# A change to a kernel

A Trainium2 kernel in Tile for eight cores. Each change is traced through the code before it is run; then its result is given, and at the end why.

## The inputs

From the reference program:

~~~python
kernel_name = 'mk_xattn_ffn_d1_seqx_r4_f18d63'
~~~

The reference program's inputs, by name, type and shape, before any split over the cores:

~~~text
x: bfloat16 [32, 112, 256]
ctx_1024: bfloat16 [32, 375, 256]
L0_xattn_ln_l_w: bfloat16 [256]
L0_xattn_ln_l_b: bfloat16 [256]
L0_xattn_ln_c_w: bfloat16 [256]
L0_xattn_ln_c_b: bfloat16 [256]
L0_xattn_Wq: bfloat16 [256, 1024]
L0_xattn_Wkv: bfloat16 [256, 2048]
L0_xattn_Wo: bfloat16 [1024, 256]
L0_xattn_bo: bfloat16 [256]
L0_ffn_w1_w: bfloat16 [1024, 256]
L0_ffn_w1_s: bfloat16 [1024]
L0_ffn_w2_w: bfloat16 [1024, 256]
L0_ffn_w2_s: bfloat16 [1024]
L0_ffn_h1_w: bfloat16 [1024, 1024]
L0_ffn_h1_s: bfloat16 [1024]
L0_ffn_h2_w: bfloat16 [1024, 1024]
L0_ffn_h2_s: bfloat16 [1024]
L0_ffn_w3_w: bfloat16 [256, 1024]
L0_ffn_w3_s: bfloat16 [256]
~~~

## The kernel

This version passes the check below.

~~~python
import concourse.bass as bass
import concourse.tile as tile
from concourse import mybir
from concourse.masks import make_identity
BF = mybir.dt.bfloat16
F32 = mybir.dt.float32
ACT = mybir.ActivationFunctionType
ALU = mybir.AluOpType
PSUM = bass.MemoryType.PSUM
NB = 4
N = 112
S = 375
SP_ = 125
D = 256
H = 16
DH = 64
INNER = 1024
HID = 1024
EPS = 1e-5
CLIP = 11.0
NWARM = 44
GROUPS = [list(range(8))]
ORDER = (
    15, 27, 32, 37, 57, 22, 42, 46, 61, 71, 52, 77, 67, 92, 0, 82, 115, 7, 87, 122,
    13, 95, 105, 101, 135, 112, 125, 141, 132, 145, 460, 490, 466, 470, 496, 167, 476, 157, 151, 1020,
    172, 162, 510, 177, 540, 1052, 516, 183, 1027, 480, 520, 1032, 530, 547, 526, 188, 537, 550, 1037, 487,
    1041, 1057, 560, 1046, 1078, 192, 262, 1100, 201, 2514, 207, 257, 566, 590, 1107, 453, 580, 1132, 596, 1112,
    196, 448, 587, 2519, 556, 443, 1062, 1137, 570, 1066, 267, 1143, 500, 252, 1118, 576, 458, 272, 506, 2572,
    214, 278, 1071, 1180, 2567, 1121, 1082, 1126, 1187, 283, 1089, 1146, 2582, 288, 1151, 1157, 2577, 301, 228, 2524,
    1162, 296, 362, 293, 347, 240, 1192, 218, 352, 230, 1198, 357, 246, 223, 2529, 367, 1201, 1090, 1212, 373,
    1206, 1217, 600, 236, 1097, 1260, 606, 1222, 2587, 1238, 2534, 1226, 640, 2592, 1231, 630, 378, 1292, 646, 1297,
    610, 636, 1267, 309, 1303, 381, 660, 2603, 617, 670, 620, 397, 676, 1242, 650, 1169, 386, 627, 666, 657,
    391, 1272, 2613, 680, 1249, 2607, 700, 311, 710, 317, 706, 687, 690, 2539, 1340, 717, 323, 696, 1170, 1372,
    1278, 740, 2598, 1377, 1281, 790, 1177, 1250, 746, 2544, 1286, 797, 325, 1306, 1257, 760, 1383, 331, 1317, 810,
    1347, 335, 1352, 2618, 816, 2549, 800, 2622, 766, 1420, 1311, 1357, 807, 341, 780, 1322, 730, 786, 1427, 2628,
    750, 1361, 1329, 1432, 720, 1366, 757, 770, 1386, 1397, 1452, 1391, 404, 1457, 1438, 2637, 2643, 1500, 1441, 1402,
    1446, 2632, 1409, 776, 1532, 736, 1537, 726, 1478, 1330, 1507, 406, 2554, 412, 820, 1543, 1512, 1463, 850, 417,
    1466, 840, 1517, 1337, 826, 1580, 1471, 857, 2304, 1410, 1521, 1587, 420, 846, 1482, 880, 1557, 426, 1592, 1489,
    900, 887, 906, 1598, 2648, 1417, 1526, 1612, 1546, 2559, 950, 1617, 2305, 956, 2652, 1551, 1622, 920, 1601, 2312,
    1490, 2564, 1562, 926, 1638, 430, 2317, 1606, 2322, 940, 1497, 436, 890, 2328, 947, 1660, 896, 2662, 1569, 1626,
    910, 2333, 1692, 830, 916, 1697, 2338, 860, 1631, 1667, 870, 836, 1703, 1672, 2698, 2340, 930, 1642, 2346, 1678,
    2682, 1740, 2693, 1649, 867, 1681, 2703, 937, 1686, 2730, 1772, 1706, 2673, 1777, 1711, 1747, 2736, 1783, 2678, 1722,
    876, 2747, 2668, 2705, 1752, 1717, 1758, 1570, 1729, 2658, 1761, 1650, 2711, 1577, 1766, 2715, 2722, 1786, 1657, 1820,
    1798, 1791, 2727, 2350, 1827, 2740, 2688, 2356, 1832, 1730, 2752, 960, 980, 1837, 1802, 1841, 1737, 2360, 1809, 966,
    1877, 1852, 1846, 970, 2367, 986, 2755, 2372, 2377, 2760, 1857, 2383, 2765, 977, 1900, 2388, 2770, 1863, 1932, 1810,
    1866, 2392, 1000, 2777, 1871, 2395, 1817, 2780, 2401, 1006, 1882, 2785, 1937, 1889, 2830, 1907, 1943, 2790, 1912, 2836,
    2805, 1918, 2847, 2840, 1921, 2795, 2852, 1926, 1980, 1958, 1946, 2012, 1951, 2017, 2801, 1962, 2811, 2023, 2815, 1987,
    1969, 1992, 1890, 2822, 2060, 1997, 2827, 2001, 990, 2067, 2006, 2855, 2038, 2072, 996, 2880, 2092, 2026, 2885, 2077,
    2097, 2031, 2860, 1897, 2103, 2865, 2081, 2042, 2870, 2086, 2117, 2049, 1970, 2106, 2877, 2890, 2111, 1977, 2895, 2122,
    2140, 2409, 2901, 1010, 2906, 2172, 2147, 2129, 2152, 2050, 2177, 2157, 1017, 2220, 2057, 2410, 2252, 2227, 2130, 2182,
    2257, 2161, 3000, 2232, 2166, 2975, 2262, 2417, 2186, 2238, 3005, 2198, 2422, 2191, 2427, 2137, 2910, 2241, 2980, 2202,
    2246, 2985, 2277, 2433, 2209, 2266, 2935, 2438, 2271, 2990, 2443, 2915, 2996, 2282, 2920, 2289, 2925, 3010, 2931, 3015,
    2940, 3021, 2945, 3026, 2950, 2445, 2210, 2956, 2452, 2290, 2961, 2217, 3040, 2297, 3030, 3046, 3057, 2455, 3037, 3050,
    2461, 3065, 3062, 3075, 3071, 2465, 3082, 3087, 2965, 2472, 2477, 2482, 3090, 2972, 2488, 3095, 3100, 2493, 3105, 3115,
    2497, 3111, 3120, 2500, 3125, 2507, 3130, 3363, 3368, 3200, 3388, 3136, 3225, 3206, 3394, 3165, 3231, 3217, 3170, 3242,
    3175, 3374, 3396, 3140, 3145, 3210, 3404, 3376, 3235, 3222, 3180, 3247, 3150, 3384, 3186, 3155, 3275, 3161, 3280, 3285,
    3290, 3250, 3296, 3255, 3260, 3265, 3190, 3271, 3300, 3197, 3305, 3408, 3310, 3414, 3325, 3330, 3335, 3340, 3416, 3315,
    3346, 3424, 3321, 3350, 3357, 3428, 3448, 3434, 3454, 3436, 3456, 3444, 3464,
)
def input_shard_spec():
    b = (("core_a", "core_b", "hbm"), None, None)
    return {"x": b, "ctx_1024": b}
class Res:
    def __init__(self, cap):
        self.cap, self.allocs = cap, []
class Tok:
    def __init__(self, res):
        self.res, self.users, self.left, self.end, self.idx, self.tile = res, 0, 0, 0, None, None
class Step:
    def __init__(self, engs, fn, prio, deps, acq, use, lat, ready):
        self.engs, self.fn, self.prio, self.deps = engs, fn, prio, deps
        self.acq, self.use, self.lat, self.ready = acq, use, lat, ready
        self.end = None
class Sched:
    ENGINES = ("PE", "ACT", "DVE", "POOL", "SP")
    def __init__(self):
        self.steps = []
    def add(self, engs, fn, prio, deps=(), acq=(), use=(), lat=None, ready=0):
        s = Step(engs, fn, prio, [d for d in deps if d is not None], list(acq), list(use), lat, ready)
        for t in set(s.acq + s.use):
            t.users += 1
            t.left += 1
        self.steps.append(s)
        return s
    def run(self):
        assert sorted(o // 5 for o in ORDER) == list(range(len(self.steps)))
        for o in ORDER:
            s, e = self.steps[o // 5], self.ENGINES[o % 5]
            assert e in s.engs
            for k in s.acq:
                k.idx = len(k.res.allocs) % k.res.cap
                k.res.allocs.append(k)
            s.fn(e)
PR = {
    "ln": -120, "tr": -1510, "q": -780, "k": -3250, "v": 4040, "v2": 7980,
    "qk": 6380, "mx": -410, "clip": 1540, "pv": -2870, "xb": 5700, "w": -1000,
    "ch0": -1170, "ch1": -10110, "ch2": -2290, "ch3": -880, "sc": 5680, "f1": -1200,
    "f1e": -4470, "h1": 2920, "h1e": 3690, "exc": 6729, "h2": 19380, "h2e": -6990,
}
def mmc(cols):
    return 0.5128 * cols
def kernel(tc, ins, outs):
    nc = tc.nc
    x, ctx = ins["x"], ins["ctx_1024"]
    Wq, Wkv, Wo = ins["L0_xattn_Wq"], ins["L0_xattn_Wkv"], ins["L0_xattn_Wo"]
    out = outs[0]
    V, A, G, P = nc.vector, nc.scalar, nc.gpsimd, nc.tensor
    with (
        tc.tile_pool(name="const", bufs=1) as cp,
        tc.tile_pool(name="ps_proj", bufs=4, space=PSUM) as pproj,
        tc.tile_pool(name="ps_s", bufs=2, space=PSUM) as pss,
    ):
        def bufs(n, shape, dt, name):
            return [cp.tile(shape, dt, name=f"{name}{i}") for i in range(n)]
        ctx_sb = bufs(NB, [SP_, 3, D], BF, "ctx")
        x_sb = cp.tile([N, NB, D], BF, name="x_sb")
        wq = cp.tile([128, 2, INNER], BF, name="wq")
        wkv = cp.tile([128, 2, 2 * INNER], BF, name="wkv")
        wo = cp.tile([128, 8, D], BF, name="wo")
        vec_sb = cp.tile([8, 128], BF, name="vec_sb")
        s_bc = bufs(4, [128, HID], BF, "s_bc")
        bo_bc = cp.tile([N, D], BF, name="bo_bc")
        s3_bc = cp.tile([128, D], BF, name="s3_bc")
        ident = cp.tile([128, 128], BF, name="ident")
        nhalf = cp.tile([128, 4], F32, name="nhalf")
        vec = cp.tile([128, 8], F32, name="vec")
        NPB = 4
        vaug = bufs(2, [128, 3, H, DH + 1], BF, "vaug")
        pbuf = bufs(NPB, [N, 4, 384], BF, "pbuf")
        ptb = bufs(NPB, [128, 12 * N + 16], BF, "ptb")
        w1T = cp.tile([128, 2, HID], BF, name="w1T")
        w2T = cp.tile([128, 2, HID], BF, name="w2T")
        h1T = cp.tile([128, 8, HID], BF, name="h1T")
        h2T = cp.tile([128, 8, HID], BF, name="h2T")
        w3T = cp.tile([128, 8, D], BF, name="w3T")
        cz = bufs(2, [128, 4, D], BF, "cz")
        cT = bufs(2, [128, 2, S], BF, "cT")
        kT = bufs(2, [128, 8, S], BF, "kT")
        qT = cp.tile([128, 8, NB, 128], BF, name="qT")
        xb = cp.tile([N, NB, D], F32, name="xb")
        x1 = cp.tile([N, NB, D], F32, name="x1")
        zT = cp.tile([128, 2, NB, N], BF, name="zT")
        NSC = 5
        scl = bufs(NSC, [N, 2, S + 1], F32, "scl")
        mx = bufs(NSC, [N, 2], F32, "mx")
        bias = bufs(NSC, [N, 2], F32, "bias")
        osb = bufs(2, [N, INNER], BF, "osb")
        oT = bufs(2, [128, 8, N], BF, "oT")
        rcs = bufs(2, [N, 4], F32, "rc")
        wk_v = Wkv[:, :].rearrange("(k p) o -> p k o", p=128)
        wq_v = Wq[:, :].rearrange("(k p) o -> p k o", p=128)
        HI = INNER // 2
        def load_ctx(b):
            nc.sync.dma_start(out=ctx_sb[b][:], in_=ctx[b].rearrange("(p j) d -> p j d", j=3))
        load_ctx(0)
        A.dma_start(out=x_sb[:, 0:1, :], in_=x[0:1, :, :].rearrange("b n d -> n b d"))
        rows = {}
        r = 0
        for nm in ["L0_xattn_ln_c_w", "L0_xattn_ln_c_b", "L0_xattn_ln_l_w", "L0_xattn_ln_l_b"]:
            A.dma_start(out=vec_sb[r:r + 2, :], in_=ins[nm][:].rearrange("(r p) -> r p", p=128))
            rows[nm] = r
            r += 2
        nc.sync.dma_start(out=wkv[:, :, 0:HI], in_=wk_v[:, :, 0:HI])
        nc.sync.dma_start(out=wq[:, :, 0:HI], in_=wq_v[:, :, 0:HI])
        nc.sync.dma_start(out=wkv[:, :, HI:INNER], in_=wk_v[:, :, HI:INNER])
        nc.sync.dma_start(out=wq[:, :, HI:], in_=wq_v[:, :, HI:])
        nc.sync.dma_start(out=wkv[:, :, INNER:INNER + HI], in_=wk_v[:, :, INNER:INNER + HI])
        load_ctx(1)
        nc.sync.dma_start(out=x_sb[:, 1:, :], in_=x[1:, :, :].rearrange("b n d -> n b d"))
        nc.sync.dma_start(out=wkv[:, :, INNER + HI:], in_=wk_v[:, :, INNER + HI:])
        load_ctx(2)
        load_ctx(3)
        nc.sync.dma_start(out=bo_bc[:], in_=ins["L0_xattn_bo"][:].unsqueeze(0).to_broadcast([N, D]))
        nc.sync.dma_start(out=wo[:], in_=Wo[:, :].rearrange("(j p) o -> p j o", p=128))
        for k, nm in enumerate(["L0_ffn_w1_s", "L0_ffn_w2_s", "L0_ffn_h1_s", "L0_ffn_h2_s"]):
            nc.sync.dma_start(out=s_bc[k][:], in_=ins[nm][:].unsqueeze(0).to_broadcast([128, HID]))
        nc.sync.dma_start(out=s3_bc[:], in_=ins["L0_ffn_w3_s"][:].unsqueeze(0).to_broadcast([128, D]))
        def col(nm, k):
            return vec[:, rows[nm] + k:rows[nm] + k + 1]
        make_identity(nc, ident[:])
        G.memset(nhalf[:], -0.5)
        sc = Sched()
        R_pj, R_sps = Res(4), Res(2)
        def alloc(tok, pool, shape, dt, name):
            tok.tile = pool.tile(shape, dt, name=name)
            return tok.tile
        def pj(tok, dt=F32):
            return alloc(tok, pproj, [128, 512 if dt == F32 else 1024], dt, "pj")
        def copy(e, o, i):
            A.copy(o, i) if e == "ACT" else V.tensor_copy(o, i)
        nln = [0]
        etab = cp.tile([128, 1], F32, name="etab")
        G.memset(etab[:], 0.0)
        def layernorm(parts, deps, prio, hold=None, act=False):
            i = nln[0]
            nln[0] += 1
            nt = sum(len(p[0]) for p in parts)
            rws = max(p[2] for p in parts)
            st = cp.tile([128, nt, 6], F32, name=f"st{i}")
            mv = cp.tile([128, nt, 2], F32, name=f"mv{i}")
            ve = cp.tile([128, nt], F32, name=f"ve{i}")
            rs = cp.tile([128, nt], F32, name=f"rs{i}")
            nm = cp.tile([128, nt], F32, name=f"nm{i}")
            if len(parts) > 1:
                G.memset(ve[:], 1.0)
                G.memset(mv[:], 0.0)
            idx, s1, j0 = [], [], 0
            for src, dst, r, mul, add, engs, ready, tok in parts:
                for j in range(len(src)):
                    s1.append(sc.add({"DVE": 335}, lambda e, j=j, j0=j0, src=src, r=r: V.bn_stats(st[:r, j0 + j, :], src[j]), prio, deps, ready=ready))
                idx.append(j0)
                j0 += len(src)
            def aggr(e):
                for p, j0 in zip(parts, idx):
                    for j in range(len(p[0])):
                        V.bn_aggr(mv[:p[2], j0 + j, :], st[:p[2], j0 + j, :])
            def root(e):
                for p, j0 in zip(parts, idx):
                    r, n = p[2], len(p[0])
                    G.tensor_scalar(ve[:r, j0:j0 + n], mv[:r, j0:j0 + n, 1], p[3], p[4], ALU.mult, ALU.add)
                G.tensor_tensor(rs[:rws, :], ve[:rws, :], nhalf[:rws, :nt], ALU.pow)
            def aggr1(e, p=None, j0=0):
                r, n = p[2], len(p[0])
                for j in range(n):
                    V.bn_aggr(mv[:r, j0 + j, :], st[:r, j0 + j, :])
                V.tensor_scalar(ve[:r, j0:j0 + n], mv[:r, j0:j0 + n, 1], p[3], p[4], ALU.mult, ALU.add)
            def sqrt(e, r, n, j0):
                A.activation(ve[:r, j0:j0 + n], ve[:r, j0:j0 + n], ACT.Sqrt)
            def recip(e, r, n, j0):
                V.reciprocal(rs[:r, j0:j0 + n], ve[:r, j0:j0 + n])
            need_nm = [set(p[5]) != {"DVE"} for p in parts]
            def negm(e):
                G.tensor_scalar(nm[:rws, :], mv[:rws, :, 0], -1.0, None, ALU.mult)
                G.tensor_tensor(nm[:rws, :], nm[:rws, :], rs[:rws, :], ALU.mult)
            if act:
                s3, prev = [], None
                for n, (p, j0) in enumerate(zip(parts, idx)):
                    r, w = p[2], len(p[0])
                    pr = prio - 50 + 25 * n
                    a = sc.add({"DVE": 75 * w + 70}, lambda e, p=p, j0=j0: aggr1(e, p, j0), pr, s1[j0:j0 + w])
                    prev = sc.add({"ACT": 200}, lambda e, r=r, w=w, j0=j0: sqrt(e, r, w, j0), pr, [a, prev], ready=1400)
                    s3.append(sc.add({"DVE": 75}, lambda e, r=r, w=w, j0=j0: recip(e, r, w, j0), pr, [prev]))
                sc.add({"ACT": 1500}, lambda e: A.activation(etab[:], etab[:], ACT.Exp), prio - 4000, [prev])
            else:
                s2 = sc.add({"DVE": 75 * nt + 60}, aggr, prio, s1)
                s3 = sc.add({"POOL": 750 + 80 * nt + 153 * len(parts)}, root, prio, [s2])
                sn = sc.add({"POOL": 330}, negm, prio, [s3]) if any(need_nm) else s3
            out_steps = []
            for (src, dst, r, mul, add, engs, ready, tok), j0, need in zip(parts, idx, need_nm):
                n = len(src)
                s4 = s3[len(out_steps)] if act else sn if need else s3
                res = []
                more = []
                if hold and out_steps:
                    more = [out_steps[0][0]]
                for j in range(n):
                    def ap(e, j=j, c=j0 + j, src=src, dst=dst, r=r):
                        if e == "DVE":
                            V.tensor_scalar(dst(j), src[j], mv[:r, c, 0:1], rs[:r, c:c + 1], ALU.subtract, ALU.mult)
                        elif e == "ACT":
                            A.activation(dst(j), src[j], ACT.Identity, scale=rs[:r, c:c + 1], bias=nm[:r, c:c + 1])
                        else:
                            G.tensor_scalar(dst(j), src[j], rs[:r, c:c + 1], nm[:r, c:c + 1], ALU.mult, ALU.add)
                    res.append(sc.add(dict(engs), ap, prio, [s4] + more + (res[:1] if tok else []), acq=[tok] if tok and j == 0 else (),
                                      use={t for t in (tok, hold) if t}))
                out_steps.append(res)
            return out_steps
        def vec_t(dst, src, n):
            tok = Tok(R_pj)
            a = sc.add({"PE": 60}, lambda e: P.transpose(pj(tok, BF)[:, 0:n], src[:], ident[0:n, 0:n]), -900 if n == 8 else 900,
                       ready=5000 if n == 8 else 14000, acq=[tok])
            return sc.add({"DVE": 80}, lambda e: V.tensor_copy(dst[:], tok.tile[:, 0:n]), -900 if n == 8 else 900, [a], use=[tok])
        s_vec = vec_t(vec, vec_sb, 8)
        def memsets(e):
            G.memset(qT[:, :, :, N:].rearrange("p m b n -> p (m b) n"), 0.0)
            for t in vaug:
                G.memset(t[:, :, :, DH:DH + 1], 1.0)
            for t in pbuf:
                G.memset(t[:, :, S:384], 0.0)
            for t in ptb:
                G.memset(t[:, 12 * N:], 0.0)
        s_mem = sc.add({"POOL": 1500}, memsets, -500, ready=6500)
        t_warm = Tok(R_pj)
        def warm(e):
            w = pj(t_warm)[:, 0:128]
            for _ in range(NWARM):
                P.matmul(w, lhsT=ident[:], rhs=ident[:], start=True, stop=True)
        sc.add({"PE": 4500}, warm, -3000, ready=1200, acq=[t_warm])
        R_cz, R_cT, R_kT, R_va = Res(2), Res(2), Res(2), Res(2)
        t_cT = [Tok(R_cT) for _ in range(NB)]
        t_kT = [Tok(R_kT) for _ in range(NB)]
        t_va = [Tok(R_va) for _ in range(NB)]
        ctx_ready = [2700, 9500, 12000, 13000]
        x_ready = [3200, 10000, 10000, 10000]
        czT = bufs(2, [128, 8, 128], BF, "czT")
        lTb = bufs(2, [128, 2, N], BF, "lT")
        R_lT, R_czT = Res(2), Res(2)
        for t in cz:
            G.memset(t[96:, :, :], 0.0)
        s_cT, s_q = [], {}
        for b in range(NB):
            pr, prt = (b * 800 + PR["ln"], b * 800 + PR["tr"]) if b else (-1000, -750)
            t_lT, t_cz, t_czT = Tok(R_lT), Tok(R_cz), Tok(R_czT)
            pc = ([ctx_sb[b][:, j, :] for j in range(3)], lambda j, t=t_cz: cz[t.idx][:SP_, j, :], SP_, 1.0, EPS,
                  {"POOL": 550, "DVE": 256, "ACT": 490} if b else {"DVE": 256}, ctx_ready[b], t_cz)
            px = ([x_sb[:, b, :]], lambda j, t=t_cz: cz[t.idx][:N, 3, :], N, 1.0 + EPS, EPS * EPS,
                  {"POOL": 550, "DVE": 256, "ACT": 490} if b else {"DVE": 256}, x_ready[b], None)
            ap, apx = layernorm([pc, px], ap[:1] if b else (), pr, t_cz, act=b == 0)
            wc = [(col("L0_xattn_ln_c_w", k), col("L0_xattn_ln_c_b", k)) for k in range(2)]
            wl = [(col("L0_xattn_ln_l_w", k), col("L0_xattn_ln_l_b", k)) for k in range(2)]
            def affine(e, o, i, w):
                if e == "ACT":
                    A.activation(o, i, ACT.Identity, scale=w[0], bias=w[1])
                else:
                    (V if e == "DVE" else G).tensor_scalar(o, i, w[0], w[1], ALU.mult, ALU.add)
            ev = []
            if b:
                def xbar(e, t=t_cz, u=t_czT):
                    nc.sync.dma_start_transpose(out=czT[u.idx][:], in_=cz[t.idx][:].rearrange("p j d -> p (j d)"))
                xb_ = sc.add({"SP": 1220}, xbar, prt, ap + apx + ([xb_] if b > 1 else []), acq=[t_czT, t_cT[b]], use=[t_cz], lat=1900)
            for k in range(2):
                tok = Tok(R_pj)
                def tr(e, k=k, tok=tok, t=t_cz):
                    tp = pj(tok, BF)
                    for j in range(3):
                        P.transpose(tp[:, j * 126:j * 126 + SP_], cz[t.idx][:SP_, j, k * 128:(k + 1) * 128], ident[0:SP_, 0:SP_])
                def evac(e, b=b, k=k, tok=tok, u=t_czT, w=wc[k]):
                    if b:
                        i = czT[u.idx][:, 0:6, :].rearrange("p (j k) s -> p j k s", k=2)[:, :, k, 0:SP_]
                    else:
                        i = tok.tile[:, 0:378].rearrange("p (j s) -> p j s", j=3)[:, :, 0:SP_]
                    affine(e, cT[t_cT[b].idx][:, k, :].rearrange("p (j s) -> p j s", j=3), i, w)
                if b:
                    a, us, en = xb_, t_czT, {"POOL": 830, "DVE": 385, "ACT": 600}
                else:
                    a, us, en = sc.add({"PE": 200}, tr, prt, ap, acq=[tok] + ([] if k else [t_cT[b]]), use=[t_cz]), tok, {"DVE": 381, "ACT": 550}
                s_tr0 = s_tr0 if k else a
                ev.append(sc.add(en, evac, prt, [a, s_tr0, s_vec], use=[us, t_cT[b]]))
            s_cT.append(ev)
            tok = Tok(R_pj)
            def trx(e, tok=tok, t=t_cz):
                tp = pj(tok, BF)
                for k in range(2):
                    P.transpose(tp[:, k * N:(k + 1) * N], cz[t.idx][:N, 3, k * 128:(k + 1) * 128], ident[0:N, 0:N])
            def evx(e, b=b, tok=tok, t=t_lT, u=t_czT, wl=wl):
                for k in range(2):
                    i = czT[u.idx][:, 6 + k, 0:N] if b else tok.tile[:, k * N:(k + 1) * N]
                    affine(e, lTb[t.idx][:, k, :], i, wl[k])
            if b:
                a, us, en = xb_, t_czT, {"POOL": 600, "DVE": 330}
            else:
                a, us, en = sc.add({"PE": 130}, trx, prt, apx, acq=[tok], use=[t_cz]), tok, {"DVE": 480, "ACT": 660}
            s_lT = sc.add(en, evx, prt, [a, s_vec], acq=[t_lT], use=[us, t_lT])
            for m0, nm in (((0, 2), (2, 2), (4, 4)) if b == 0 else ((0, 4), (4, 4))):
                tok = Tok(R_pj)
                def mm(e, b=b, m0=m0, nm=nm, tok=tok, t=t_lT):
                    ps = pj(tok)
                    for m in range(nm):
                        for k in range(2):
                            P.matmul(ps[:, m * N:(m + 1) * N], lhsT=wq[:, k, (m0 + m) * 128:(m0 + m + 1) * 128], rhs=lTb[t.idx][:, k, :], start=(k == 0), stop=(k == 1))
                def evac(e, b=b, m0=m0, nm=nm, tok=tok):
                    o, i = qT[:, m0:m0 + nm, b, 0:N], tok.tile[:, 0:nm * N].rearrange("p (m n) -> p m n", n=N)
                    if e == "DVE":
                        V.tensor_scalar(o, i, DH ** -0.5, None, ALU.mult)
                    else:
                        A.mul(o, i, DH ** -0.5)
                pq = (8 * b + m0) * 100 + PR["q"]
                a = sc.add({"PE": 115 * nm}, mm, pq, [s_lT], acq=[tok], use=[t_lT], ready=6000 if m0 < 4 else 7500)
                sq = sc.add({"DVE": nm * 117 + 65, "ACT": nm * 93 + 51}, evac, pq, [a], use=[tok])
                for m in range(m0, m0 + nm):
                    s_q[b, m] = sq
        def xb_prep(j):
            return lambda e: G.tensor_tensor(xb[:, j, :], x_sb[:, j, :], bo_bc[:], ALU.add)
        s_xb = [sc.add({"POOL": 700}, xb_prep(j), PR["xb"], ready=16000) for j in range(NB)]
        vrows = [128, 128, S - 256]
        s_k, s_v = {}, {}
        for b in range(NB):
            for m in range(8):
                tok = Tok(R_pj)
                def mm(e, b=b, m=m, tok=tok):
                    ps = pj(tok)
                    for k in range(2):
                        P.matmul(ps[:, 0:S], lhsT=wkv[:, k, m * 128:(m + 1) * 128], rhs=cT[t_cT[b].idx][:, k, :], start=(k == 0), stop=(k == 1))
                def evac(e, b=b, m=m, tok=tok):
                    copy(e, kT[t_kT[b].idx][:, m, :], tok.tile[:, 0:S])
                pr = (8 * b + m) * 100 + PR["k"]
                a = sc.add({"PE": 385}, mm, pr, s_cT[b] + ([k0] if m else []), acq=[tok] + ([] if m else [t_kT[b]]),
                           use=[t_cT[b]], ready=5200 if m < 4 else 7000)
                k0 = k0 if m else a
                s_k[b, m] = sc.add({"ACT": 363, "DVE": 455}, evac, pr, [a], use=[tok, t_kT[b]])
            for hf in range(2):
                for c in range(3):
                    tok = Tok(R_pj)
                    def mm(e, b=b, c=c, hf=hf, tok=tok):
                        ps, r = pj(tok), vrows[c]
                        for k in range(2):
                            P.matmul(ps[:r, :], lhsT=cT[t_cT[b].idx][:, k, c * 128:c * 128 + r],
                                     rhs=wkv[:, k, INNER + hf * 512:INNER + (hf + 1) * 512], start=(k == 0), stop=(k == 1))
                    def evac(e, b=b, c=c, hf=hf, tok=tok):
                        r = vrows[c]
                        copy(e, vaug[t_va[b].idx][:r, c, hf * 8:(hf + 1) * 8, 0:DH], tok.tile[:r, :].rearrange("p (h d) -> p h d", d=DH))
                    pr = 800 * b + PR["v2" if hf else "v"]
                    first = hf == 0 and c == 0
                    a = sc.add({"PE": 527}, mm, pr, s_cT[b] + ([] if first else [v0]), acq=[tok] + ([t_va[b]] if first else []),
                               use=[t_cT[b]], ready=11000)
                    v0 = a if first else v0
                    s_v[b, hf, c] = sc.add({"ACT": 478, "DVE": 597}, evac, pr, [a, s_mem], use=[tok, t_va[b]])
        NS = 8 * NB
        R_scl, R_pb, R_pt, R_os, R_oT = Res(NSC), Res(NPB), Res(NPB), Res(2), Res(2)
        t_sps = [Tok(R_sps) for _ in range(NS)]
        t_scl = [Tok(R_scl) for _ in range(NS)]
        t_pb = [Tok(R_pb) for _ in range(NS // 2)]
        t_pt = [Tok(R_pt) for _ in range(NS // 2)]
        t_os = [Tok(R_os) for _ in range(NB)]
        t_oT = [Tok(R_oT) for _ in range(NB)]
        s_exp, s_exp0, s_tp, s_pv, s_qk = {}, {}, {}, {}, {}
        for i in range(NS):
            b, m = divmod(i, 8)
            g = i // 2
            pr = i * 100
            def qk(e, i=i, b=b):
                for n in (i, i + 1):
                    m, t = n % 8, alloc(t_sps[n], pss, [128, 2, 512], F32, "sps")
                    for hh in range(2):
                        P.matmul(t[:, hh, 0:S], lhsT=qT[hh * 64:(hh + 1) * 64, m, b, :], rhs=kT[t_kT[b].idx][hh * 64:(hh + 1) * 64, m, :], start=True, stop=True)
            def rowmax(hh, i=i):
                def f(e):
                    n = t_scl[i].idx
                    V.tensor_scalar(scl[n][:, hh, 0:S], t_sps[i].tile[:N, hh, 0:S], -CLIP, None, ALU.max, ALU.max, accum_out=mx[n][:, hh:hh + 1])
                return f
            def mkbias(e, i=i):
                n = t_scl[i].idx
                (V if e == "DVE" else G).tensor_scalar(bias[n][:], mx[n][:], CLIP, -1.0, ALU.min, ALU.mult)
            def exps(hh, i=i, g=g):
                def f(e):
                    n = t_scl[i].idx
                    A.activation(pbuf[t_pb[g].idx][:, (i % 2) * 2 + hh, 0:S], scl[n][:, hh, 0:S], ACT.Exp, bias=bias[n][:, hh:hh + 1])
                return f
            def clip(h0, h1, g=g):
                def f(e):
                    p = pbuf[t_pb[g].idx][:, h0:h1, 0:S]
                    (V if e == "DVE" else G).tensor_scalar(p, p, 1.0, None, ALU.min)
                return f
            if i % 2 == 0:
                s_qk[i] = s_qk[i + 1] = sc.add({"PE": 610}, qk, pr + PR["qk"], [s_mem, s_k[b, m], s_q[b, m], s_k[b, m + 1], s_q[b, m + 1], s_qk.get(i - 1)],
                                               acq=[t_sps[i], t_sps[i + 1]], use=[t_kT[b]])
            a = s_qk[i]
            r0 = sc.add({"DVE": 455}, rowmax(0), pr + PR["mx"], [a], acq=[t_scl[i]], use=[t_sps[i]])
            r1 = sc.add({"DVE": 455}, rowmax(1), pr + PR["mx"], [a, r0], use=[t_sps[i], t_scl[i]])
            bi = sc.add({"POOL": 180, "DVE": 72}, mkbias, pr + PR["mx"] + 10, [r1], use=[t_scl[i]])
            e0 = sc.add({"ACT": 499}, exps(0), pr, [bi, s_exp.get(i - 1), s_mem], acq=[t_pb[g]] if i % 2 == 0 else [], use=[t_scl[i], t_pb[g]])
            s_exp0[i] = e0
            s_exp[i] = e1 = sc.add({"ACT": 499}, exps(1), pr, [bi, e0], use=[t_scl[i], t_pb[g]])
            if i % 2 == 0:
                continue
            c0 = sc.add({"POOL": 1310, "DVE": 167}, clip(0, 1), pr - 100, [s_exp0[i - 1]], use=[t_pb[g]])
            cl = sc.add({"DVE": 362}, clip(1, 4), pr + PR["clip"], [e1, s_exp[i - 1]], use=[t_pb[g]])
            def ptr(e, g=g):
                nc.sync.dma_start_transpose(out=ptb[t_pt[g].idx][:, 0:12 * N].rearrange("p (c n) -> p c n", n=N),
                                            in_=pbuf[t_pb[g].idx][:].rearrange("p h s -> p (h s)"))
            s_tp[g] = sc.add({"SP": 1500}, ptr, pr + 60, [cl, c0, s_tp.get(g - 1)], acq=[t_pt[g]], use=[t_pb[g]], lat=1900)
            gg = g % 4
            tok, t_rc = Tok(R_pj), None
            def pv(e, b=b, g=g, gg=gg, tok=tok):
                PT, va = ptb[t_pt[g].idx], vaug[t_va[b].idx]
                ops = pj(tok)[:, 0:4 * (DH + 1)].rearrange("p (h d) -> p h d", d=DH + 1)
                for hh in range(4):
                    for c in range(3):
                        r = vrows[c]
                        o0 = (hh * 3 + c) * N
                        P.matmul(ops[:, hh, :], lhsT=PT[:r, o0:o0 + 128], rhs=va[:r, c, gg * 4 + hh, :], start=(c == 0), stop=(c == 2))
            def pvev(e, b=b, g=g, gg=gg, tok=tok):
                ops, rc = tok.tile[:, 0:4 * (DH + 1)].rearrange("p (h d) -> p h d", d=DH + 1), rcs[g % 2]
                V.reciprocal(rc[:], ops[:N, :, DH])
                V.tensor_tensor(
                    osb[t_os[b].idx][:, gg * 256:(gg + 1) * 256].rearrange("p (h d) -> p h d", d=DH),
                    ops[:N, :, 0:DH], rc[:].unsqueeze(2).to_broadcast([N, 4, DH]), ALU.mult)
            a = sc.add({"PE": 400}, pv, pr + PR["pv"], [s_tp[g]] + [s_v[b, gg // 2, c] for c in range(3)], acq=[tok], use=[t_pt[g], t_va[b]])
            s_pv[g] = sc.add({"DVE": 460}, pvev, pr + PR["pv"] + 10, [a, s_pv.get(g - 1)], acq=[t_os[b]] if gg == 0 else [], use=[tok, t_os[b]])
        R_fz = Res(2)
        fz = bufs(2, [N, D], BF, "fz")
        s_zT, s_x1 = {}, {}
        for b in range(NB):
            rush = b in (1, NB - 1)
            pr = PR[f"ch{b}"]
            if not rush:
                def otr(e, b=b):
                    nc.sync.dma_start_transpose(out=oT[t_oT[b].idx][:], in_=osb[t_os[b].idx][:])
                so = sc.add({"SP": 1100}, otr, pr, [s_pv[4 * b + gg] for gg in range(4)], acq=[t_oT[b]], use=[t_os[b]], lat=1900)
            else:
                tok = Tok(R_pj)
                def otr(e, b=b, tok=tok):
                    tp = pj(tok, BF)
                    for j in range(8):
                        P.transpose(tp[:, j * N:(j + 1) * N], osb[t_os[b].idx][:, j * 128:(j + 1) * 128], ident[0:N, 0:N])
                def otev(e, b=b, tok=tok):
                    copy(e, oT[t_oT[b].idx][:].rearrange("p j n -> p (j n)"), tok.tile[:, 0:8 * N])
                a = sc.add({"PE": 520}, otr, pr, [s_pv[4 * b + gg] for gg in range(4)], acq=[tok], use=[t_os[b]])
                so = sc.add({"DVE": 530, "ACT": 800}, otev, pr, [a], acq=[t_oT[b]], use=[tok])
            tok = Tok(R_pj)
            def womm(e, b=b, tok=tok):
                ps = pj(tok)
                for j in range(8):
                    P.matmul(ps[:N, 0:D], lhsT=oT[t_oT[b].idx][:, j, :], rhs=wo[:, j, :], start=(j == 0), stop=(j == 7))
            def woev(e, b=b, tok=tok):
                V.tensor_tensor(x1[:, b, :], tok.tile[:N, 0:D], xb[:, b, :], ALU.add)
            a = sc.add({"PE": 1050}, womm, pr, [so], acq=[tok], use=[t_oT[b]])
            s_x1[b] = sc.add({"DVE": 331}, woev, pr, [a, s_xb[b]], use=[tok])
            t_fz = Tok(R_fz)
            (ap,) = layernorm([([x1[:, b, :]], lambda j, t=t_fz: fz[t.idx][:], N, 1.0, EPS,
                                {"DVE": 330, "ACT": 490} if rush else {"POOL": 550, "ACT": 490}, 0, t_fz)], [s_x1[b]], pr)
            tok = Tok(R_pj)
            def ztr(e, t=t_fz, tok=tok):
                tp = pj(tok, BF)
                for k in range(2):
                    P.transpose(tp[:, k * N:(k + 1) * N], fz[t.idx][:, k * 128:(k + 1) * 128], ident[0:N, 0:N])
            def zev(e, b=b, tok=tok):
                copy(e, zT[:, :, b, :], tok.tile[:, 0:2 * N].rearrange("p (k n) -> p k n", k=2))
            a = sc.add({"PE": 130}, ztr, pr, ap, acq=[tok], use=[t_fz])
            s_zT[b] = sc.add({"DVE": 190, "ACT": 240}, zev, pr, [a], use=[tok])
        s_w = {}
        wpieces = [("w1", w1T[:], ins["L0_ffn_w1_w"][:, :]), ("w2", w2T[:], ins["L0_ffn_w2_w"][:, :])]
        for key, t, nm in (("h1", h1T, "L0_ffn_h1_w"), ("h2", h2T, "L0_ffn_h2_w")):
            for q in range(4):
                wpieces.append((f"{key}{q}", t[:, :, q * 256:(q + 1) * 256], ins[nm][q * 256:(q + 1) * 256, :]))
        wpieces.insert(10, ("w3", w3T[:], ins["L0_ffn_w3_w"][:, :]))
        prev = None
        for n, (key, o, i) in enumerate(wpieces):
            prev = s_w[key] = sc.add({"SP": 2115}, lambda e, o=o, i=i: nc.sync.dma_start_transpose(out=o, in_=i), n * 200 + PR["w"],
                                     [prev], lat=1900, ready=15000)
        def scaled(view, s_, deps, prio):
            def f(e):
                (V if e == "DVE" else G).tensor_tensor(view, view, s_, ALU.mult)
            return sc.add({"POOL": 2100, "DVE": 600}, f, prio, deps)
        s_sc = {}
        for n, (key, t) in enumerate((("w1", w1T), ("w2", w2T))):
            s_sc[key] = [scaled(t[:, k, :], s_bc[n][:], [s_w[key]], PR["sc"] + n) for k in range(2)]
        for n, (key, t) in enumerate((("h1", h1T), ("h2", h2T))):
            for q in range(4):
                c = slice(q * 256, (q + 1) * 256)
                s_sc[f"{key}{q}"] = [scaled(t[:, 4 * h:4 * h + 4, c], s_bc[2 + n][:, c].unsqueeze(1).to_broadcast([128, 4, 256]),
                                            [s_w[f"{key}{q}"]], PR["sc"] + 200 + 800 * n + q * 100) for h in range(2)]
        def fold(k):
            return lambda e: (V if e == "DVE" else G).tensor_tensor(w3T[:, k, :], w3T[:, k, :], s3_bc[:], ALU.mult)
        s_fold = [sc.add({"POOL": 550, "DVE": 200}, fold(k), 5000, [s_w["w3"]]) for k in range(8)]
        R_sil = Res(2)
        sil = bufs(2, [128, 4 * N], F32, "sil")
        hbuf = bufs(4, [128, 8, 2 * N], BF, "hbuf")
        raw = bufs(2, [128, 8, N], F32, "raw")
        y = cp.tile([N, NB, D], BF, name="y")
        done = s_exp[NS - 1]
        s_y, s_raw1, h1_out = {}, [], {}
        UC = 448 / 1.2 + 51
        UV = 510 / .96
        excursion = []
        def ffn(b, early, prf, peh, w3p):
            hb = 2 * (b // 2)
            hs = slice((b % 2) * N, (b % 2) * N + N)
            hA, hB = hbuf[hb][:, :, hs], hbuf[hb + 1][:, :, hs]
            hC = hA
            s_a = []
            for u in range(2):
                ta, tb, ts = Tok(R_pj), Tok(R_pj), Tok(R_sil)
                def mm(tok, w, u=u):
                    def f(e):
                        ps = pj(tok)
                        for m in range(4):
                            c = (4 * u + m) * 128
                            for k in range(2):
                                P.matmul(ps[:, m * N:(m + 1) * N], lhsT=w[:, k, c:c + 128], rhs=zT[:, k, b, :], start=(k == 0), stop=(k == 1))
                    return f
                def th(e, ta=ta, ts=ts):
                    A.activation(sil[ts.idx][:], ta.tile[:, 0:4 * N], ACT.Tanh, scale=0.5)
                def gate(e, ta=ta, ts=ts):
                    V.scalar_tensor_tensor(sil[ts.idx][:], sil[ts.idx][:], 1.0, ta.tile[:, 0:4 * N], ALU.add, ALU.mult)
                def gate2(e, tb=tb, ts=ts, u=u):
                    V.scalar_tensor_tensor(hA[:, 4 * u:4 * u + 4, :], tb.tile[:, 0:4 * N].rearrange("p (m n) -> p m n", n=N), 0.5,
                                           sil[ts.idx][:].rearrange("p (m n) -> p m n", n=N), ALU.mult, ALU.mult)
                p1, p2 = prf[0] + 40 * u, peh[0] + 40 * u
                a1 = sc.add({"PE": 8 * mmc(N)}, mm(ta, w1T), p1, [s_zT[b]] + s_sc["w1"], acq=[ta])
                t1 = sc.add({"ACT": UC}, th, p2, [a1], acq=[ts], use=[ta])
                b1 = sc.add({"PE": 8 * mmc(N)}, mm(tb, w2T), p1 + 5, [s_zT[b], a1] + s_sc["w2"], acq=[tb])
                t2 = sc.add({"DVE": UV}, gate, p2, [t1], use=[ta, ts])
                s_a.append(sc.add({"DVE": UV}, gate2, p2, [t2, b1], use=[tb, ts]))
            src, s_src = hA, s_a
            for li, (w, key, dst) in enumerate(((h1T, "h1", hB), (h2T, "h2", hC))):
                s_n = []
                for u in range(2):
                    tok = Tok(R_pj)
                    def mm(m, tok=tok, w=w, src=src, u=u):
                        def f(e):
                            ps = tok.tile if m else pj(tok)
                            c = (4 * u + m) * 128
                            for k in range(8):
                                P.matmul(ps[:, m * N:(m + 1) * N], lhsT=w[:, k, c:c + 128], rhs=src[:, k, :], start=(k == 0), stop=(k == 7))
                        return f
                    def evac(e, tok=tok, u=u, dst=dst, b=b):
                        i = tok.tile[:, 0:4 * N].rearrange("p (m n) -> p m n", n=N)
                        if early:
                            copy(e, raw[b][:, 4 * u:4 * u + 4, :], i)
                        else:
                            A.activation(dst[:, 4 * u:4 * u + 4, :], i, ACT.Gelu)
                    p1, p2 = prf[1 + li] + 40 * u, peh[1 + li] + 40 * u
                    a = None
                    for m in range(4):
                        a = sc.add({"PE": 8 * mmc(N)}, mm(m), p1, s_src + s_sc[f"{key}{2 * u + m // 2}"] + [a] + ([] if early else [done]),
                                   acq=[] if m else [tok], use=[tok])
                    s_n.append(sc.add({"ACT": UC, "DVE": UV} if early else {"ACT": UC}, evac, p2, [a] + ([] if early else [done]), use=[tok]))
                if early:
                    def gelu2(e, b=b, dst=dst):
                        A.activation(dst[:], raw[b][:], ACT.Gelu)
                    if li == 0:
                        excursion.append((gelu2, s_n))
                        yield
                        s_n = [excursion[-1]]
                    else:
                        s_n = [sc.add({"ACT": 840}, gelu2, p2, s_n + [done])]
                src, s_src = dst, s_n
            tok = Tok(R_pj)
            def mm3(e, tok=tok):
                ps = pj(tok)
                for k in range(8):
                    P.matmul(ps[:N, 0:D], lhsT=hC[:, k, :], rhs=w3T[:, k, :], start=(k == 0), stop=(k == 7))
            def yev(e, tok=tok):
                V.tensor_tensor(y[:, b, :], tok.tile[:N, 0:D], x1[:, b, :], ALU.add)
            a = sc.add({"PE": 1050}, mm3, w3p, s_src + s_fold, acq=[tok])
            s_y[b] = sc.add({"DVE": 331}, yev, w3p, [a, s_x1[b]], use=[tok])
            yield
        fe = [ffn(b, True, [PR[k] + 20 * b for k in ("f1", "h1", "h2")], [PR[k] + 20 * b for k in ("f1e", "h1e", "h2e")], 6350 + b) for b in range(2)]
        for g in fe:
            next(g)
        gel = [g for g, _ in excursion]
        excursion.append(sc.add({"ACT": 2566 + 1680}, lambda e: [g(e) for g in gel], PR["exc"], [d for _, ds in excursion for d in ds]))
        for g in fe:
            next(g)
        for b, base, w3p in ((2, 6200, 6650), (3, 6400, 6700)):
            p = [base + 100 * i for i in range(3)]
            next(ffn(b, False, p, p, w3p))
        host = [kT[0], kT[1], vaug[0], vaug[1]]
        flat = ["p m s -> p (m s)", "p m s -> p (m s)", "p c h d -> p (c h d)", "p c h d -> p (c h d)"]
        ev = [t[:].rearrange(f)[0:N, 0:8 * D].rearrange("p (r f) -> p r f", r=8) for t, f in zip(host, flat)]
        pieces = [(0, 0, N), (1, 0, N), (2, 0, N), (3, 0, 64), (3, 64, N)]
        box = {}
        def opening(e):
            box["cm"] = tc.collective(replica_groups=GROUPS, shared_outs=ev, sems=len(pieces))
            box["cc"] = box["cm"].__enter__()
        def send(n, b, p0, p1):
            def f(e):
                cc = box["cc"]
                inc = cc.remote_dma_broadcast_einops(ev[b][p0:p1], y[p0:p1, b, :], remote_sem=cc.sems[n], repeat="R p f -> S p R f")
                cc.wait_inc(cc.sems[n], inc, acquire=[ev[b][p0:p1]])
            return f
        def store(b, p0, p1):
            return lambda e: nc.sync.dma_start(out=out[:, p0:p1, :].rearrange("(r b) n d -> n r b d", b=NB)[:, :, b, :], in_=ev[b][p0:p1])
        s_open = sc.add({"POOL": 300}, opening, 9000, [s_pv[NS // 2 - 1], s_zT[3], s_w["h23"], s_w["w3"]], lat=2000)
        prev = s_open
        for n, (b, p0, p1) in enumerate(pieces):
            prev = sc.add({"POOL": 100}, send(n, b, p0, p1), 9000, [s_y[b], prev], lat=500)
            moved = sc.add({"SP": 11.5 * (p1 - p0)}, lambda e: None, 9000 + 10 * n, [prev])
            wait = sc.add({"ACT": 0}, lambda e: None, 9001 + 10 * n, [moved], lat=1000)
            sc.add({"SP": 12.3 * (p1 - p0)}, store(b, p0, p1), 9001 + 10 * n, [wait])
        engines = {mybir.EngineType.PE, mybir.EngineType.Activation, mybir.EngineType.DVE, mybir.EngineType.Pool, mybir.EngineType.SP}
        with tc.manual_schedule(engines=engines):
            sc.run()
            box["cm"].__exit__(None, None, None)
~~~

## The check

Each version is built for the chip and then run in the instruction-level simulator with its race detector on. The run must end, and the outputs must be finite and agree with the reference within bounds. A version can fail by a data race, a semaphore race, a deadlock, NaN or inf, wrong values, a read of memory that it has not written, or a refusal by the build. The simulator fills memory that was never written with NaN and refuses most reads of bytes that still belong to an earlier tile. Tile gives a tile its slot at its first write; tiles of one tag take their slots in the order in which the code first writes them, while other ready work may be reordered; a deadlock over slots is found when the kernel is built.

## Change 1, to the kernel above

~~~diff
--- before.py
+++ after.py
@@ -18,42 +18,42 @@
 HID = 1024
 EPS = 1e-5
 CLIP = 11.0
-NWARM = 44
+NWARM = 32
 GROUPS = [list(range(8))]
 ORDER = (
-    15, 27, 32, 37, 57, 22, 42, 46, 61, 71, 52, 77, 67, 92, 0, 82, 115, 7, 87, 122,
-    13, 95, 105, 101, 135, 112, 125, 141, 132, 145, 460, 490, 466, 470, 496, 167, 476, 157, 151, 1020,
-    172, 162, 510, 177, 540, 1052, 516, 183, 1027, 480, 520, 1032, 530, 547, 526, 188, 537, 550, 1037, 487,
-    1041, 1057, 560, 1046, 1078, 192, 262, 1100, 201, 2514, 207, 257, 566, 590, 1107, 453, 580, 1132, 596, 1112,
-    196, 448, 587, 2519, 556, 443, 1062, 1137, 570, 1066, 267, 1143, 500, 252, 1118, 576, 458, 272, 506, 2572,
-    214, 278, 1071, 1180, 2567, 1121, 1082, 1126, 1187, 283, 1089, 1146, 2582, 288, 1151, 1157, 2577, 301, 228, 2524,
-    1162, 296, 362, 293, 347, 240, 1192, 218, 352, 230, 1198, 357, 246, 223, 2529, 367, 1201, 1090, 1212, 373,
-    1206, 1217, 600, 236, 1097, 1260, 606, 1222, 2587, 1238, 2534, 1226, 640, 2592, 1231, 630, 378, 1292, 646, 1297,
-    610, 636, 1267, 309, 1303, 381, 660, 2603, 617, 670, 620, 397, 676, 1242, 650, 1169, 386, 627, 666, 657,
-    391, 1272, 2613, 680, 1249, 2607, 700, 311, 710, 317, 706, 687, 690, 2539, 1340, 717, 323, 696, 1170, 1372,
-    1278, 740, 2598, 1377, 1281, 790, 1177, 1250, 746, 2544, 1286, 797, 325, 1306, 1257, 760, 1383, 331, 1317, 810,
-    1347, 335, 1352, 2618, 816, 2549, 800, 2622, 766, 1420, 1311, 1357, 807, 341, 780, 1322, 730, 786, 1427, 2628,
-    750, 1361, 1329, 1432, 720, 1366, 757, 770, 1386, 1397, 1452, 1391, 404, 1457, 1438, 2637, 2643, 1500, 1441, 1402,
-    1446, 2632, 1409, 776, 1532, 736, 1537, 726, 1478, 1330, 1507, 406, 2554, 412, 820, 1543, 1512, 1463, 850, 417,
-    1466, 840, 1517, 1337, 826, 1580, 1471, 857, 2304, 1410, 1521, 1587, 420, 846, 1482, 880, 1557, 426, 1592, 1489,
-    900, 887, 906, 1598, 2648, 1417, 1526, 1612, 1546, 2559, 950, 1617, 2305, 956, 2652, 1551, 1622, 920, 1601, 2312,
-    1490, 2564, 1562, 926, 1638, 430, 2317, 1606, 2322, 940, 1497, 436, 890, 2328, 947, 1660, 896, 2662, 1569, 1626,
-    910, 2333, 1692, 830, 916, 1697, 2338, 860, 1631, 1667, 870, 836, 1703, 1672, 2698, 2340, 930, 1642, 2346, 1678,
-    2682, 1740, 2693, 1649, 867, 1681, 2703, 937, 1686, 2730, 1772, 1706, 2673, 1777, 1711, 1747, 2736, 1783, 2678, 1722,
-    876, 2747, 2668, 2705, 1752, 1717, 1758, 1570, 1729, 2658, 1761, 1650, 2711, 1577, 1766, 2715, 2722, 1786, 1657, 1820,
-    1798, 1791, 2727, 2350, 1827, 2740, 2688, 2356, 1832, 1730, 2752, 960, 980, 1837, 1802, 1841, 1737, 2360, 1809, 966,
-    1877, 1852, 1846, 970, 2367, 986, 2755, 2372, 2377, 2760, 1857, 2383, 2765, 977, 1900, 2388, 2770, 1863, 1932, 1810,
-    1866, 2392, 1000, 2777, 1871, 2395, 1817, 2780, 2401, 1006, 1882, 2785, 1937, 1889, 2830, 1907, 1943, 2790, 1912, 2836,
-    2805, 1918, 2847, 2840, 1921, 2795, 2852, 1926, 1980, 1958, 1946, 2012, 1951, 2017, 2801, 1962, 2811, 2023, 2815, 1987,
-    1969, 1992, 1890, 2822, 2060, 1997, 2827, 2001, 990, 2067, 2006, 2855, 2038, 2072, 996, 2880, 2092, 2026, 2885, 2077,
-    2097, 2031, 2860, 1897, 2103, 2865, 2081, 2042, 2870, 2086, 2117, 2049, 1970, 2106, 2877, 2890, 2111, 1977, 2895, 2122,
-    2140, 2409, 2901, 1010, 2906, 2172, 2147, 2129, 2152, 2050, 2177, 2157, 1017, 2220, 2057, 2410, 2252, 2227, 2130, 2182,
-    2257, 2161, 3000, 2232, 2166, 2975, 2262, 2417, 2186, 2238, 3005, 2198, 2422, 2191, 2427, 2137, 2910, 2241, 2980, 2202,
-    2246, 2985, 2277, 2433, 2209, 2266, 2935, 2438, 2271, 2990, 2443, 2915, 2996, 2282, 2920, 2289, 2925, 3010, 2931, 3015,
+    15, 27, 32, 42, 46, 37, 52, 57, 61, 71, 67, 22, 177, 183, 0, 7, 77, 92, 13, 82,
+    115, 87, 122, 105, 95, 135, 112, 101, 145, 142, 125, 151, 460, 490, 466, 167, 470, 496, 157, 476,
+    172, 162, 131, 272, 540, 278, 510, 547, 480, 516, 520, 487, 188, 1020, 526, 192, 530, 1052, 550, 206,
+    203, 262, 560, 196, 537, 580, 1027, 214, 566, 1032, 590, 556, 1057, 453, 596, 570, 2514, 1037, 257, 1041,
+    587, 448, 1100, 1046, 1062, 267, 500, 1078, 1066, 1107, 576, 507, 2519, 1071, 228, 1112, 1132, 218, 1082, 240,
+    1137, 443, 230, 2572, 246, 1089, 1180, 1143, 236, 1118, 2567, 223, 1121, 1187, 458, 1126, 600, 1157, 2524, 1192,
+    1146, 640, 2583, 607, 630, 646, 1197, 2577, 610, 636, 660, 1212, 616, 670, 2529, 666, 252, 620, 676, 367,
+    1090, 1217, 626, 373, 650, 1151, 1097, 1260, 656, 1222, 1162, 680, 1201, 2534, 1292, 283, 700, 1206, 1297, 2588,
+    1226, 710, 1237, 1267, 706, 690, 2592, 716, 1169, 1272, 1231, 687, 1303, 696, 288, 1340, 1242, 730, 291, 303,
+    362, 1249, 1372, 720, 298, 736, 1377, 726, 347, 1383, 352, 1278, 309, 2613, 1170, 357, 1281, 1286, 1177, 2539,
+    1306, 1317, 1347, 1311, 1250, 1352, 1322, 1420, 1257, 311, 2544, 317, 1358, 323, 1427, 1361, 740, 1432, 1366, 790,
+    1397, 747, 1438, 1386, 378, 325, 797, 1329, 381, 2618, 2622, 760, 386, 397, 335, 332, 766, 2549, 1452, 391,
+    810, 2628, 1457, 800, 816, 2632, 780, 1500, 786, 1462, 2607, 806, 404, 341, 1532, 2603, 1391, 1537, 1330, 1441,
+    2554, 2597, 750, 820, 1446, 1402, 850, 1507, 1466, 1512, 756, 1543, 826, 412, 418, 1580, 1409, 407, 1471, 1337,
+    1518, 2638, 1521, 1482, 420, 1587, 856, 2304, 880, 1557, 426, 1592, 900, 886, 1612, 2559, 950, 1526, 1598, 907,
+    920, 2653, 956, 1410, 1617, 926, 430, 2642, 1546, 940, 1622, 436, 1417, 2305, 2564, 1551, 947, 1478, 1601, 2647,
+    840, 1606, 2312, 890, 1638, 1626, 1562, 1660, 1489, 2317, 896, 910, 2322, 2662, 846, 2328, 830, 1631, 917, 860,
+    1569, 836, 1692, 2333, 870, 1642, 2336, 2698, 930, 1697, 2693, 770, 866, 1667, 1649, 1672, 776, 2703, 1490, 876,
+    937, 1740, 1678, 1703, 1497, 2673, 1681, 2340, 1772, 2346, 1570, 1718, 1686, 1777, 2730, 1706, 1577, 2705, 1711, 1783,
+    1747, 2668, 1650, 2711, 1752, 2715, 2736, 1657, 1758, 1820, 2658, 2747, 1761, 1766, 2722, 2350, 1786, 2727, 2740, 2356,
+    1722, 960, 1798, 1827, 1729, 980, 1832, 966, 2360, 2752, 1791, 1838, 2688, 987, 1841, 970, 1802, 1846, 1878, 2367,
+    2755, 1809, 976, 2372, 2760, 2377, 1852, 2383, 2765, 1857, 1730, 2682, 1862, 1900, 2677, 2388, 1866, 1737, 2770, 2391,
+    1932, 1000, 2776, 1937, 2395, 1907, 1810, 2401, 1943, 1871, 1912, 2830, 1817, 1006, 1980, 1918, 2836, 1882, 2805, 1921,
+    2012, 1889, 2840, 1926, 2017, 1958, 2815, 2847, 1946, 1951, 1987, 2780, 2023, 1992, 2811, 2785, 1962, 1998, 2790, 2822,
+    1969, 2001, 2060, 2827, 2006, 2038, 1890, 2852, 2026, 2795, 2067, 2031, 2855, 2072, 2801, 2860, 2042, 2078, 2865, 2092,
+    2049, 2081, 2870, 2097, 2086, 1970, 1897, 2103, 2876, 2880, 2118, 1977, 2106, 2885, 2890, 2111, 2409, 2895, 2122, 2140,
+    2901, 2129, 2050, 2906, 2172, 990, 2057, 1010, 2147, 2410, 2152, 2177, 2158, 1017, 2220, 2183, 997, 2130, 2252, 2227,
+    2161, 3000, 2257, 2166, 2975, 2232, 2186, 2263, 2980, 2417, 2191, 2238, 2422, 2985, 2198, 2427, 2241, 2137, 2910, 2246,
+    2990, 2202, 2278, 2266, 2935, 2209, 2997, 2271, 2915, 2433, 2920, 2282, 2925, 2289, 2438, 3005, 2931, 3010, 2443, 3015,
     2940, 3021, 2945, 3026, 2950, 2445, 2210, 2956, 2452, 2290, 2961, 2217, 3040, 2297, 3030, 3046, 3057, 2455, 3037, 3050,
     2461, 3065, 3062, 3075, 3071, 2465, 3082, 3087, 2965, 2472, 2477, 2482, 3090, 2972, 2488, 3095, 3100, 2493, 3105, 3115,
-    2497, 3111, 3120, 2500, 3125, 2507, 3130, 3363, 3368, 3200, 3388, 3136, 3225, 3206, 3394, 3165, 3231, 3217, 3170, 3242,
-    3175, 3374, 3396, 3140, 3145, 3210, 3404, 3376, 3235, 3222, 3180, 3247, 3150, 3384, 3186, 3155, 3275, 3161, 3280, 3285,
+    2497, 3111, 3120, 2500, 3125, 2506, 3130, 3363, 3200, 3368, 3388, 3136, 3225, 3206, 3394, 3165, 3231, 3217, 3170, 3242,
+    3175, 3374, 3396, 3210, 3140, 3222, 3145, 3404, 3376, 3235, 3180, 3247, 3150, 3384, 3186, 3155, 3275, 3161, 3280, 3285,
     3290, 3250, 3296, 3255, 3260, 3265, 3190, 3271, 3300, 3197, 3305, 3408, 3310, 3414, 3325, 3330, 3335, 3340, 3416, 3315,
     3346, 3424, 3321, 3350, 3357, 3428, 3448, 3434, 3454, 3436, 3456, 3444, 3464,
 )
~~~

### Trace

1. The diff, in order.
 - Hunk line 1: `NWARM` goes from 44 to 32. It touches the loop in `warm`, one `ps_proj` slot (`t_warm`), and `ident` as operand.
 - Hunk line 2: most of `ORDER` is replaced. Each entry is `step*5 + engine`. It touches no shape or tile declaration, but it sets the emission order of every step, the engine of flexible steps, and the order in which `Tok` indices and PSUM tiles are taken.

2. `NWARM`. `P.matmul(w, lhsT=ident[:], rhs=ident[:], start=True, stop=True)` runs 32 times in place of 44. Each one overwrites the same `[128,128]` region and nothing reads `t_warm`'s tile. `make_identity(nc, ident[:])` is emitted before `sc.run()`. No value depends on the count, so this part closes.

3. What does `run` enforce? It asserts that `o // 5` over `ORDER` is a permutation of the steps and that `e in s.engs`; then it calls `s.fn(e)`. The `deps` list is stored by `Step.__init__` but never read in `run`. So a dependency holds only if `ORDER` itself places the producer before the consumer. Tile derives its waits from accesses in the order the code issues them: a reader emitted before its writer gets a write-after-read edge, not a read-after-write one. The new list must therefore be tested against `deps` by hand.

4. Step numbers. `vec_t` adds 0 (PE) and 1 (DVE); `s_mem` is 2; `warm` is 3. For b=0, `layernorm` adds `bn_stats` 4, 5, 6 for the three ctx parts and 7 for x. With `act=True` it then adds 8 `aggr1`, 9 `sqrt`, 10 `recip` for ctx; 11, 12, 13 for x; 14 for `etab`; 15, 16, 17 for the ctx apply and 18 for the x apply. Then come 19/20 and 21/22 (transposes and evacuations), 23/24 (x), and 25 to 30 (q). Engine codes are 0 PE, 1 ACT, 2 DVE, 3 POOL, 4 SP. The old list agrees: 15 is step 3 on PE, 13 is step 2 on POOL, 46 is step 9 on ACT.

5. First trips of the old list: `15, 27, 32, 37, 57, 22, 42, 46` is steps 3, 5, 6, 7, 11, 4, 8, 9. Steps 4, 5 and 6 all come before 8, so the three statistics exist before the aggregate.

6. First trips of the new list: `15, 27, 32, 42, 46, 37, 52, 57, 61, 71, 67, 22` is steps 3, 5, 6, 8, 9, 7, 10, 11, 12, 14, 13, 4. Step 8 now stands before step 4. Does step 8 need step 4? Its body is `V.bn_aggr(mv[:r, j0 + j, :], st[:r, j0 + j, :])` for j = 0, 1, 2 with `j0 = 0`, r = 125. It reads `st[:125, 0, :]`, whose only writer is `V.bn_stats(st[:r, j0 + j, :], src[j])` with j = 0, which is step 4 (entry 22). Entry 22 comes eight places later on the same engine. So `st0`'s first group is read before any write to it.

7. Could something else have filled `st0[:, 0, :]`? `layernorm` issues `G.memset(ve[:], 1.0)` and `G.memset(mv[:], 0.0)` when there are two parts; `st` gets no memset. The tile `st0` is one buffer in a pool with `bufs=1` under its own name, so no earlier version of it holds data. The question is followed to the failure: unwritten bytes are consumed.

8. b=1 numbering. Steps 31, 32, 33 are the ctx `bn_stats`, 34 the x one, 35 `aggr`, 36 `root`, 37 `negm`, 38 to 40 the ctx apply, 41 the x apply, 42 `xbar`. As entries: 157, 162, 167, 172, then 177 (DVE), 183 (POOL), 188 (POOL), and 214 (SP). The new list has `22, 177, 183, 0, 7, 77` near its head, and 167, 157, 172, 162 come only in its second and third rows. So `aggr` for b=1 reads all four groups of `st1` while none has been written, and no write to `st1` of any kind has been emitted. The old list has 167, 157, 172, 162 before 177.

9. Middle check, b=2. Steps 50 to 53 are entries 252, 257, 262, 267; `aggr` is 272 and `root` is 278. The new third line begins `172, 162, 131, 272, 540, 278`, while 262 first appears on the next line, 267 and 257 after that, and 252 much later. The old list has 262, 257, 267, 252 and then 272. The same inversion appears for a third batch, on a tile `st2` not yet written at all.

10. Other changes, briefly. Engine reassignments seen: 131 for 132 (step 26, q evacuation, `DVE` or `ACT`), 206 for 207 (step 41, apply, three engines allowed), 203 for 201 (step 40, POOL allowed), 607 for 606 (step 121, a copy on `ACT` or `DVE`). These keep `e in s.engs` true. The full permutation was not counted entry by entry; the heads of the rows show substitutions within the same steps.

11. Slot tokens. Entry 77 (step 15) acquires `t_cz` for b=0 and writes `cz[0]`, after 52 (recip). The reads of `mv` and `rs` there are ordered behind 42 and 52, but they carry whatever step 8 produced. Nothing here repairs step 6.

12. What form does the failure take? Could the late `bn_stats` be reordered ahead of the reader? Steps run inside `tc.manual_schedule(engines=engines)` in emission order, and an access-tracked reader issued before a writer is kept before it. So the answer is no, on every schedule. For `st0` the slot exists, since steps 5 and 6 wrote groups 1 and 2, but group 0 is raw fill. For `st1` and `st2` there is no first write at all before the read, so the tile has no slot when it is read. Both are reads of memory never written. If execution continued, the fill is NaN and would pass through `mv`, `ve`, `sqrt` and `rs` into `cz`.

13. Weighing. The certain fault is the read-before-write of the layernorm statistics: entries 42 before 22, 177 before 157/162/167/172, 272 before 252/257/262/267. It holds on every schedule. The read of an unwritten tile is met before any output exists, either while building or on the first `bn_aggr`. The alternative label is the NaN that the read would spread. No semaphore or slot cycle is needed to explain a failure. The forecast is a failure as a read of never-written memory, with NaN as the second choice.

Verdict before the run: it reads memory that it has not written, or goes out of bounds (chance of passing: 3 in 100).

### Result

The version read memory that it had not written, or went out of bounds.

~~~text
concourse.bass_interp.WorkerFailure: Worker process crashed during simulation: 1 (exit code 1), 2 (exit code 1), 3 (exit code 1), 4 (exit code 1), 5 (exit code 1), 6 (exit code 1), 7 (exit code 1), 8 (exit code 1)
Worker 1 raised RuntimeError: Attempt to read data for sbuf tensor st0_203 (id: 75) accessed memory that's uninitialized
(The other workers' errors are in this exception's `raised`, and on stderr.)
~~~

## Trying a fix

Steps 6, 8 and 9 found it: the message names `st0_203`, step 6's tile. The same slip stands in batch 3, where 367 precedes 347, 352, 357 and 362. The repair must put every batch's statistics before its aggregate; moving the entries keeps `NWARM = 32` and the new schedule.

~~~diff
--- before.py
+++ after.py
@@ -22,14 +22,14 @@
 GROUPS = [list(range(8))]
 ORDER = (
-    15, 27, 32, 42, 46, 37, 52, 57, 61, 71, 67, 22, 177, 183, 0, 7, 77, 92, 13, 82,
+    15, 27, 32, 22, 42, 46, 37, 52, 57, 61, 71, 67, 0, 7, 77, 92, 13, 82,
     115, 87, 122, 105, 95, 135, 112, 101, 145, 142, 125, 151, 460, 490, 466, 167, 470, 496, 157, 476,
-    172, 162, 131, 272, 540, 278, 510, 547, 480, 516, 520, 487, 188, 1020, 526, 192, 530, 1052, 550, 206,
+    172, 162, 177, 183, 131, 540, 510, 547, 480, 516, 520, 487, 188, 1020, 526, 192, 530, 1052, 550, 206,
     203, 262, 560, 196, 537, 580, 1027, 214, 566, 1032, 590, 556, 1057, 453, 596, 570, 2514, 1037, 257, 1041,
     587, 448, 1100, 1046, 1062, 267, 500, 1078, 1066, 1107, 576, 507, 2519, 1071, 228, 1112, 1132, 218, 1082, 240,
     1137, 443, 230, 2572, 246, 1089, 1180, 1143, 236, 1118, 2567, 223, 1121, 1187, 458, 1126, 600, 1157, 2524, 1192,
-    1146, 640, 2583, 607, 630, 646, 1197, 2577, 610, 636, 660, 1212, 616, 670, 2529, 666, 252, 620, 676, 367,
-    1090, 1217, 626, 373, 650, 1151, 1097, 1260, 656, 1222, 1162, 680, 1201, 2534, 1292, 283, 700, 1206, 1297, 2588,
+    1146, 640, 2583, 607, 630, 646, 1197, 2577, 610, 636, 660, 1212, 616, 670, 2529, 666, 252, 272, 278, 620, 676,
+    1090, 1217, 626, 650, 1151, 1097, 1260, 656, 1222, 1162, 680, 1201, 2534, 1292, 283, 700, 1206, 1297, 2588,
     1226, 710, 1237, 1267, 706, 690, 2592, 716, 1169, 1272, 1231, 687, 1303, 696, 288, 1340, 1242, 730, 291, 303,
-    362, 1249, 1372, 720, 298, 736, 1377, 726, 347, 1383, 352, 1278, 309, 2613, 1170, 357, 1281, 1286, 1177, 2539,
+    362, 1249, 1372, 720, 298, 736, 1377, 726, 347, 1383, 352, 1278, 309, 2613, 1170, 357, 367, 373, 1281, 1286, 1177, 2539,
     1306, 1317, 1347, 1311, 1250, 1352, 1322, 1420, 1257, 311, 2544, 317, 1358, 323, 1427, 1361, 740, 1432, 1366, 790,
     1397, 747, 1438, 1386, 378, 325, 797, 1329, 381, 2618, 2622, 760, 386, 397, 335, 332, 766, 2549, 1452, 391,
~~~

Every `bn_stats` of the four input batches now precedes its `bn_aggr`, and each `root` still precedes its `negm` (188, 283, 378). The moved steps acquire no token, so slot indices stay as they were, and the list keeps its permutation. The FFN norms already stand in order. The risk is a second misplaced dependency elsewhere in the long list; following the tokens and producers through it showed at most four live `ps_proj` tiles and no other inversion. Chance of passing: 90 in 100.

The patched version passed the check.

The run confirms that the version with all the moves passes; no run tested one move alone, and the patched version was not run on a chip. The patch cures the fault and keeps `NWARM = 32`. It gives up only the early places of 177/183, 272/278 and 367/373, and the late place of 22. For batch 0 another mend shows in the code: 42 and its dependents could move behind 22.

## Why change 1 failed

The rule comes from the code and the message: `sc.run()` never reads `deps`, so issue order alone makes the dependency. Before the change each batch was protected by its order: 22 stood ahead of 42, and the other batches' statistics ahead of 177, 272 and 367.

A chip would be harmed: the aggregate would take whatever SBUF held, giving a wrong mean and variance. The Trainium skill, "PSUM — Partial Sum Buffer", calls the VectorE queue strict FIFO, so 22 cannot overtake 42.

The trace in hindsight. The forecast was right, by the right cause. Step 6 decided it, with step 3's finding that `deps` is never read in `run`; its count of eight places is right.

Recounted, steps 8 and 9 hold, but the list in step 13 is incomplete: it leaves out b=3. The patched version has none of the four inversions.

Step 12's "no slot when it is read" for `st1` and `st2` applies the check's rule about first writes; the build was not stopped by it, and no run shows more about it. Its account of the reader staying ahead of the writer agrees with the message on `st0`. The result settles step 13's "either while building or on the first `bn_aggr`": the program was built, and the simulator stopped on `st0`.

To carry over. When a hand-written issue order is replaced and the scheduler does not enforce its dependency lists, number the steps and check that every producer's entry precedes its consumer's, for each repeated batch, starting with tiles that nothing else initialises.
